# A change to a kernel

A Trainium2 kernel in raw Bass. Each change is traced through the code before it is run; then its result is given, and at the end why.

## The inputs

The reference program's inputs, by name, type and shape:

~~~text
x: float32 [16, 64, 512]
ctx_4096: float32 [16, 64, 512]
pos_BxS2: int32 [16, 64]
mask_BxSxS2_ik0: int32 [16, 64, 64]
L0_attn_mask: int32 [512, 512]
L0_attn_weight: float32 [512, 512]
L0_attn_bias: float32 [512]
L0_xattn_Wq: float32 [512, 4096]
L0_xattn_Wk: float32 [512, 1024]
L0_xattn_Wv: float32 [512, 1024]
L0_xattn_Wo: float32 [4096, 512]
L0_ffn_A: float32 [4, 16, 512]
L0_ffn_B: float32 [4, 512, 16]
L0_ffn_Wr: float32 [4, 512]
~~~

## The kernel

This version passes the check below. Parts that the changes do not touch are left out, as marked.

~~~python
from contextlib import ExitStack
import numpy as np
import concourse.bass as bass
from concourse import mybir
F32 = mybir.dt.float32
F32R = mybir.dt.float32r
I32 = mybir.dt.int32
ALU = mybir.AluOpType
ACT = mybir.ActivationFunctionType
AX = mybir.AxisListType
P = 128
HALF = P // 2
BANK = 512
HEADS, KV_HEADS, HEAD_DIM = 32, 8, 128
GROUP = HEADS // KV_HEADS
MAX_POS = 512
THETA = 10000.0
SPARSE_BLOCK = 32
EXPERTS, RANK = 4, 16
ER = EXPERTS * RANK
LORA_SCALE = 16.0 / 4.0
EPS = 1e-5
MASK_FILL = -1e9 * float(np.sqrt(HEAD_DIM))
NO_CAP = 3.0e38
C_IDENT = 0
C_BLOCKS = C_IDENT + P
C_IOTA = C_BLOCKS + P
C_TRIL = C_IOTA + MAX_POS // P
C_END = C_TRIL + EXPERTS * EXPERTS
C_ALL = C_END + MAX_POS // P * P
# ... lines 31 to 43 left out
def decoder_layer(nc, x, ctx_in, pos, smask, w_mask, w_attn, bias, wq, wk, wv, wo, lora_a, lora_b, w_router,
                  consts, out):
    B, S, E = x.shape
    TOK = B * S
    TILES = TOK // P
    CH = E // P
    UTOK = BANK
    UTILES = UTOK // P
    UB = UTOK // S
    PAIRS = KV_HEADS // 2
    PW = 2 * HEAD_DIM
    HW = GROUP * HEAD_DIM
    UNITS = TOK // UTOK
    assert (B, S, E, UNITS, CH, GROUP) == (16, 64, 512, 2, 4, 4)
    SCORE_SCALE = 1.0 / float(np.sqrt(HEAD_DIM))
# ... lines 59 to 62 left out
    v_dram = nc.dram_tensor("v_scratch", (2, KV_HEADS, P, TILES, HEAD_DIM), F32, kind="Internal").ap()
    with ExitStack() as stack:
        def sb(name, shape, dt=F32):
            return stack.enter_context(nc.sbuf_tensor(name, shape, dt))
        def sem(name):
            return stack.enter_context(nc.semaphore(name))
        bank = [stack.enter_context(nc.psum_tensor(f"bank{i}", [P, BANK], F32)) for i in range(8)]
        QK, SC, TR, WO = bank[0:2], bank[2:4], bank[4:6], bank[6:8]
        RING = [*QK, *WO]
        CTX_T = [*TR, *QK, *WO, *TR]
        W_T = [*TR, *WO]
        SMALL_T = [WO[0], QK[1]]
        LAST_OUT = [*TR, *SC]
        FFN_X = QK
        FFN_MG = [WO[0], SC[0]]
        FFN_GT = [WO[1], SC[1]]
        FFN_Y = [*TR, *TR, *WO, *TR]
        con = sb("con", [P, C_END])
        ident = con[:, C_IDENT:C_BLOCKS]
        xnT_hi = sb("xnT_hi", [P, CH, TOK], F32R)
        xnT_lo = sb("xnT_lo", [P, CH, TOK], F32R)
# ... lines 84 to 92 left out
        wq_hi, wq_lo, wo_hi, wo_lo = (v.rearrange("p a (b n) -> p (a b) n", n=HW) for v in (wq_hi, wq_lo, wo_hi, wo_lo))
        mid_hi = sb("mid_hi", [P, GROUP * UTOK], F32R)
        mid_lo = sb("mid_lo", [P, GROUP * UTOK], F32R)
        half = CH * PW
        wk_hi, wk_lo = (m[:, 0:half].rearrange("p (c n) -> p c n", c=CH) for m in (mid_hi, mid_lo))
        wv_hi, wv_lo = (m[:, half:2 * half].rearrange("p (c n) -> p c n", c=CH) for m in (mid_hi, mid_lo))
        extra_hi, extra_lo = (m[:, half:half + BANK] for m in (mid_hi, mid_lo))
        oT_hi, oT_lo = (m[:, :].rearrange("p (h t) -> p h t", h=GROUP) for m in (mid_hi, mid_lo))
        raw = sb("raw", [P, TILES, E])
        wq_raw, wo_raw = raw[:, 0:CH, :], raw[:, CH:2 * CH, :]
        norm1, norm2 = raw[:, 0:2, :], raw[:, CH:CH + 2, :]
        bias_bc = raw[:, CH + 2, :]
        gmT = raw[0:ER, CH + 3, :]
        q_mem = sb("q_mem", [P, GROUP * UTOK])
        wk_raw = q_mem[:, 0:CH * PW].rearrange("p (c n) -> p c n", c=CH)
        wv_raw = q_mem[:, CH * PW:2 * CH * PW].rearrange("p (c n) -> p c n", c=CH)
        q_rot = q_mem[:, :].rearrange("p (hp b h q) -> p hp b h q", hp=2, b=UB, h=2)
        k_rot = sb("k_rot", [P, KV_HEADS, TOK])
        w_rows = k_rot[:, 4:6, :].rearrange("p a (b n) -> p (a b) n", n=E)
        m_rows = k_rot[:, 6:8, :].rearrange("p a (b n) -> p (a b) n", n=E)
        ffn = k_rot[:, 0:6, :].rearrange("p a (b n) -> p (a b) n", n=E)
        ffn_norm, ffn_xT, ffn_out = ffn[:, 0:4, :], ffn[:, 4:8, :], ffn[:, 8:12, :]
        gated = k_rot[:, 6, 0:UTILES * ER].rearrange("p (i n) -> p i n", i=UTILES)
        rope_tmp = sb("rope_tmp", [P, 4, UTOK])
        swapped, cos_part = rope_tmp[:, 0:2, :], rope_tmp[:, 2:4, :]
        pos_f = rope_tmp[:, 0:2, :].rearrange("p a b -> p (a b)")
        pos_i = rope_tmp[:, 2:4, :].rearrange("p a b -> p (a b)").bitcast(I32)
        onehot = [m[:, :, UTOK:TOK] for m in (xnT_hi, xnT_lo)]
        soft = sb("soft", [P, 4, BANK])
        shifted, probs = soft[:, 0:2, :], soft[:, 2:4, :]
        ar_rows = soft[0:ER + EXPERTS, 2, :]
        b_rows = soft[:, 3, 0:CH * ER].rearrange("p (c r) -> p c r", c=CH)
        late = sb("late", [P, 10 * BANK], F32R)
        wT_hi, wT_lo = (late[:, n * CH * E:(n + 1) * CH * E].rearrange("p (c n) -> p c n", c=CH) for n in range(2))
        table = cap[:, :, :].rearrange("p b k -> p (b k)")[:, 0:BANK]
        xn1T_hi, xn1T_lo = late[:, 8 * BANK:9 * BANK], late[:, 9 * BANK:10 * BANK]
        table_hi, table_lo = xn1T_hi, xn1T_lo
        v_twice = late[:, 0:B * HEAD_DIM].rearrange("p (b d) -> p b d", b=B)
        v_low = late[:, B * HEAD_DIM:(B + TILES) * HEAD_DIM].rearrange("p (t d) -> p t d", t=TILES)
        pT = late[:, 6 * BANK:10 * BANK].rearrange("p (par hp n) -> p par hp n", par=2, hp=2)
        arT = sb("arT", [P, CH, ER + EXPERTS])
        bT = sb("bT", [ER, E])
# ... lines 135 to 155 left out
        d_ident, d_con, d_pos, d_mask, d_w, d_bias, d_cap, d_small = (sem(n) for n in (
            "d_ident", "d_con", "d_pos", "d_mask", "d_w", "d_bias", "d_cap", "d_small"))
# ... lines 158 to 163 left out
        qk_filled, qk_act, qk_dve = sem("qk_filled"), sem("qk_act"), sem("qk_dve")
        block_filled, block_copied = sem("block_filled"), sem("block_copied")
        v_filled, v_act, v_dve = sem("v_filled"), sem("v_act"), sem("v_dve")
        tr_filled, tr_act, tr_dve = sem("tr_filled"), sem("tr_act"), sem("tr_dve")
        wo_filled, x_added = sem("wo_filled"), sem("x_added")
        scores_ready, pT_ready, p_hi, p_lo = sem("scores_ready"), sem("pT_ready"), sem("p_hi"), sem("p_lo")
        o_filled, o_hi, o_lo = sem("o_filled"), sem("o_hi"), sem("o_lo")
        wk_hi_done, wk_split, wv_hi_done, wv_split = (sem(n) for n in ("wk_hi_done", "wk_split", "wv_hi_done", "wv_split"))
        wq_hi_done, wq_split, wo_hi_done, wo_split = (sem(n) for n in ("wq_hi_done", "wq_split", "wo_hi_done", "wo_split"))
        pos_step, hot_done, const_set, cap_step = sem("pos_step"), sem("hot_done"), sem("const_set"), sem("cap_step")
        table_hi_done, table_split = sem("table_hi_done"), sem("table_split")
        small_turned, small_copied = sem("small_turned"), sem("small_copied")
        wv0_hi_done, wv0_split = sem("wv0_hi_done"), sem("wv0_split")
        blocks_reduced, blocks_flagged, w_masked = sem("blocks_reduced"), sem("blocks_flagged"), sem("w_masked")
        ln_stats, ln_aggr, ln_var, ln_rstd, ln_out = (sem(n) for n in ("ln_stats", "ln_aggr", "ln_var", "ln_rstd", "ln_out"))
        biased = sem("biased")
        rope_sin, rotated = sem("rope_sin"), sem("rotated")
        capped, maxed, shift_done, exp_done, summed, inverted, probs_ready = (sem(n) for n in (
            "capped", "maxed", "shift_done", "exp_done", "summed", "inverted", "probs_ready"))
        f_mg, f_logit, f_max, f_cmp, f_centred, f_exp, f_rank, f_chosen, f_sum, f_inv, f_scale, f_gated, f_gT, f_gT_copied, f_y, f_out = (
            sem(n) for n in ("f_mg", "f_logit", "f_max", "f_cmp", "f_centred", "f_exp", "f_rank", "f_chosen",
                             "f_sum", "f_inv", "f_scale", "f_gated", "f_gT", "f_gT_copied", "f_y", "f_out"))
        TR_W = TILES
        TR_SETUP = TR_W + CH
        TR_STAGE1 = TR_SETUP + 4 * PAIRS
        QK_K = UNITS
        QK_Q = QK_K + KV_HEADS * UNITS
        ADDED_1 = TILES
        LAST = KV_HEADS * UNITS - 1
        def norm1_index(p):
            return 0 if isinstance(p, int) and p == 0 else 2 * p - 1
        def norm2_index(p):
            return 2 * PAIRS - 1 if isinstance(p, int) and p == PAIRS - 1 else 2 * p + 2
        def linear_x(p, j):
            if isinstance(p, int) and p == PAIRS - 1 and j == 1:
                return extra_hi, extra_lo
            return xn1T_hi, xn1T_lo
        def v_bank(v):
            return SC[v % 2][:, :].rearrange("p (t g d) -> p t g d", t=2, g=2)
        def v_stage(v, part):
            return soft[:, 2 * (v % 2) + part, :].rearrange("p (g t d) -> p t g d", t=2, g=2)
        def o_bank(b):
            return b[:, :].rearrange("p (i h q) -> p i h q", i=2, h=GROUP)
        def o_view(m, r, par):
            v = m.rearrange("p h (r i par q) -> p r par i h q", r=2, i=2, par=2)
            return v[:, r, par]
        def use_parity(use):
            return use[1] % 2
        def row_half(par):
            return slice(par * HALF, (par + 1) * HALF)
        block = stack.enter_context(nc.Block())
        @block.sync
        def _(sp):
            def load_ctx(n):
                sp.dma_start(raw[:, n, :], ctx_rows[n * P:(n + 1) * P, :]).then_inc(d_ctx[n], 16)
            def load_x(n):
                sp.dma_start(xacc[:, n, :], x_rows[n * P:(n + 1) * P, :]).then_inc(d_x[n], 16)
            def load_pair(dst, src, p, done):
                sp.dma_start(dst, src.rearrange("(c k) n -> k c n", k=P)[:, :, bass.ds(p * PW, PW)]).then_inc(done, 16)
            def load_wq(g):
                sp.dma_start(wq_raw, wq.rearrange("(c k) n -> k c n", k=P)[:, :, bass.ds(g * HW, HW)]).then_inc(d_wq, 16)
            def load_wo(g):
                sp.dma_start(wo_raw, wo[bass.ds(g * HW, HW), :].rearrange("(h d) n -> d h n", d=P)).then_inc(d_wo, 16)
            sp.dma_start(ident, consts[:, C_IDENT:C_BLOCKS]).then_inc(d_ident, 16)
            for n in range(TILES):
                load_ctx(n)
            load_pair(wv_raw, wv, 0, d_wv)
            sp.dma_start(pos_i, pos_row.unsqueeze(0).broadcast_to([P, TOK])).then_inc(d_pos, 16)
            sp.dma_start(con[:, C_BLOCKS:C_END], consts[:, C_BLOCKS:C_END]).then_inc(d_con, 16)
            sp.dma_start(table, consts[:, C_END:C_ALL]).then_inc(d_con, 16)
            sp.dma_start(m_rows.bitcast(I32), w_mask.rearrange("(c p) k -> p c k", p=P)).then_inc(d_mask, 16)
            load_pair(wk_raw, wk, 0, d_wk)
            load_x(0)
            load_x(1)
            sp.dma_start(w_rows, w_attn.rearrange("(c p) k -> p c k", p=P)).then_inc(d_w, 16)
            sp.wait_ge(tr_filled, TILES)
            sp.dma_start(bias_bc, bias.unsqueeze(0).broadcast_to([P, E])).then_inc(d_bias, 16)
            load_x(2)
            load_x(3)
            def store_v(p, v):
                for part, done in enumerate((d_vhi, d_vlo)):
                    sp.wait_ge((v_act, v_dve)[part], 4 * p + v + 1)
                    sp.dma_start(
                        v_dram[part, bass.ds(2 * p, 2), :, 2 * v:2 * v + 2, :].rearrange("g p t d -> p g (t d)"),
                        soft[:, 2 * (v % 2) + part, :].rearrange("p (g n) -> p g n", g=2),
                    ).then_inc(done[v % 2], 16)
            def next_wv(p):
                if isinstance(p, int) and p == 0:
                    sp.wait_ge(wv0_split, CH)
                else:
                    sp.wait_ge(wv_split, p)
                load_pair(wv_raw, wv, p + 1, d_wv)
            def next_wk(p):
                sp.wait_ge(wk_split, p + 1)
                load_pair(wk_raw, wk, p + 1, d_wk)
            next_wv(0)
            store_v(0, 0)
            store_v(0, 1)
            next_wk(0)
            store_v(0, 2)
            store_v(0, 3)
            for n in range(4, TILES):
                load_x(n)
            sp.wait_ge(table_split, 1)
            for h in range(2):
                sp.dma_start(cap[h * HALF:(h + 1) * HALF, :, :].bitcast(I32),
                             smask.rearrange("b q k -> q b k")).then_inc(d_cap, 16)
            store_v(1, 0)
            store_v(1, 1)
            with sp.Fori(1, PAIRS - 1) as p:
# ... lines 274 to 278 left out
                store_v(p + 1, 1)
            sp.wait_ge(tr_filled, TR_SETUP + 4 * (PAIRS - 1) + 2)
            load_wq(0)
            store_v(PAIRS - 1, 2)
            store_v(PAIRS - 1, 3)
            sp.wait_ge(wo_filled, TILES)
            def load_v(g, first=False):
                if not first:
                    sp.wait_ge(o_filled, 4 * g)
# ... lines 288 to 296 left out
            load_v(0, True)
            sp.dma_start(ar_rows[0:ER, :], lora_a.rearrange("e r k -> (e r) k")).then_inc(d_small, 16)
            sp.dma_start(ar_rows[ER:ER + EXPERTS, :], w_router).then_inc(d_small, 16)
            for c in range(CH):
                sp.dma_start(b_rows[:, c, :].rearrange("p (e r) -> p e r", e=EXPERTS),
                             lora_b[:, c * P:(c + 1) * P, :].rearrange("e p r -> p e r")).then_inc(d_small, 16)
            sp.wait_ge(tr_filled, TR_STAGE1)
            load_wo(0)
            def stage2(g):
                sp.wait_ge(wq_split, CH * (g + 1))
                load_wq(g + 1)
                sp.wait_ge(wo_split, GROUP * (g + 1))
                load_wo(g + 1)
                load_v(g + 1)
            with sp.Fori(0, KV_HEADS - 1) as g:
                stage2(g)
            for n in range(TILES):
                sp.wait_ge(f_out, n + 1)
                sp.dma_start(out_rows[n * P:(n + 1) * P, :], ffn_out[:, n % UTILES, :]).then_inc(d_out, 16)
            sp.wait_ge(d_out, 16 * TILES)
        @block.tensor
        def _(pe):
            def mm3(dst, lhs, rhs, first, last):
                pe.matmul(dst, lhs[0], rhs[0], start=first, stop=False)
                pe.matmul(dst, lhs[0], rhs[1], start=False, stop=False)
                return pe.matmul(dst, lhs[1], rhs[0], start=False, stop=last)
            def transpose_tile(dst, rows, n=CH):
                for c in range(n):
                    t = pe.transpose(dst[:, c * P:(c + 1) * P], rows[:, c * P:(c + 1) * P], ident)
                return t
            def project_v(p, v, first=False):
                if not isinstance(p, int) or 4 * p + v >= 2:
                    pe.wait_ge(v_dve, 4 * p + v - 1)
# ... lines 330 to 339 left out
            def transpose_ctx(n):
                pe.wait_ge(d_ctx[n], 16)
                if n >= 6:
                    pe.wait_ge(tr_dve, n - 5)
                transpose_tile(CTX_T[n], raw[:, n, :]).then_inc(tr_filled, 1)
            def rope_table(t):
                pe.wait_ge(hot_done, (t + 1) * (MAX_POS // P))
                for c in range(MAX_POS // P):
                    for part in (table_hi, table_lo):
                        m = pe.matmul(QK[t][:, :], part[:, c * P:(c + 1) * P], onehot[t][:, c, :],
                                      start=(c == 0 and part is table_hi), stop=(c == MAX_POS // P - 1 and part is table_lo))
                m.then_inc(qk_filled, 1)
            for n in range(TILES):
                transpose_ctx(n)
            pe.wait_ge(tr_dve, TILES)
            project_v(0, 0, first=True)
            project_v(0, 1)
# ... lines 357 to 363 left out
            def transpose_w(c):
                pe.wait_ge(w_masked, 1)
                for r in range(CH):
                    m = pe.transpose(W_T[c][:, r * P:(r + 1) * P], w_rows[:, r, c * P:(c + 1) * P], ident)
                m.then_inc(tr_filled, 1)
# ... lines 369 to 378 left out
            def project_k_tile(p, h, t):
                pe.wait_ge(qk_dve, QK_K + 4 * p + 2 * h + t - 1)
                tok = slice(t * UTOK, (t + 1) * UTOK)
                col = slice(h * HEAD_DIM, (h + 1) * HEAD_DIM)
                for c in range(CH):
                    m = mm3(QK[t][:, :], (wk_hi[:, c, col], wk_lo[:, c, col]),
                            (ctxT_hi[:, c, tok], ctxT_lo[:, c, tok]), c == 0, c == CH - 1)
                m.then_inc(qk_filled, 1)
            def project_k(p, h):
                for t in range(UNITS):
                    project_k_tile(p, h, t)
            def project_k0(n):
                project_k_tile(0, n // 2, n % 2)
            def transpose_norm(p, second):
                for j in range(2):
                    k = 4 * p + 2 * second + j
                    pe.wait_ge(ln_out, 2 * (norm2_index(p) if second else norm1_index(p)) + j + 1)
                    pe.wait_ge(tr_dve, TR_W + j + 1 if isinstance(k, int) and k < 2 else TR_SETUP + k - 1)
                    transpose_tile(TR[j], (norm2 if second else norm1)[:, j, :]).then_inc(tr_filled, 1)
            def linear(p, j):
                pe.wait_ge(tr_dve, TR_SETUP + 4 * p + j + 1)
                hi, lo = linear_x(p, j)
                for c in range(CH):
                    cols = slice(c * P, (c + 1) * P)
                    m = mm3(WO[j][:, :], (hi[:, cols], lo[:, cols]),
                            (wT_hi[:, c, :], wT_lo[:, c, :]), c == 0, c == CH - 1)
                m.then_inc(wo_filled, 1)
# ... lines 406 to 453 left out
            def next_q(g, t, h, chunks=range(CH)):
                if chunks[0] == 0:
                    pe.wait_ge(x_added, ADDED_1 + UTILES * (2 * g + t) + h - 3)
                if t == 0 and h == 0 and chunks[0] == 0:
                    pe.wait_ge(tr_dve, TR_SETUP + 4 * PAIRS)
                if t == 0 and h == 1 and chunks[0] == 0:
                    pe.wait_ge(small_copied, 2)
                project_q(1 - t, h, chunks, CH * (g + 1) if t else None)
            def scores(g, u, t):
                for hp in range(2):
                    pe.wait_ge(rotated, QK_Q + GROUP * u + 2 * hp + 2)
                    for b in range(UB):
                        m = pe.matmul(SC[hp][:, b * S:(b + 1) * S], q_rot[:, hp, b, :, :].rearrange("p h q -> p (h q)"),
                                      k_rot[:, bass.ds(g, 1), t * UTOK + b * S:t * UTOK + (b + 1) * S]
                                      .rearrange("p o k -> p (o k)"), start=True, stop=True)
                    m.then_inc(scores_ready, 1)
            def transpose_probs(u):
                for hp in range(2):
                    pe.wait_ge(probs_ready, 2 * u + hp + 1)
                    transpose_tile(SC[hp], probs[:, hp, :]).then_inc(pT_ready, 1)
# ... lines 474 to 492 left out
            def project_out(u, i, dst):
                pe.wait_ge(o_lo, 4 * u + 2 * (i // 2) + 2)
                tok = slice(i * P, (i + 1) * P)
                for h in range(GROUP):
                    m = mm3(dst[:, :], (oT_hi[:, h, tok], oT_lo[:, h, tok]),
                            (wo_hi[:, h, :], wo_lo[:, h, :]), h == 0, h == GROUP - 1)
                m.then_inc(wo_filled, 1)
# ... lines 500 to 509 left out
            def output_tile(g, u, i):
                pe.wait_ge(wo_split, GROUP * (g + 1))
                pe.wait_ge(qk_dve, QK_Q + GROUP * (u + 1) + i + 1)
                project_out(u, i, RING[i])
            def unit(g, t):
                attend(g, t)
                for i in range(UTILES):
                    output_tile(g, 2 * g + t, i)
            for h in range(GROUP):
                if h < 2:
                    pe.wait_ge(qk_dve, QK_Q - 1 + h)
                else:
                    pe.wait_ge(x_added, ADDED_1 - 3 + h)
# ... lines 523 to 528 left out
            attend(KV_HEADS - 1, 0)
            def ffn_transpose(*tiles):
                for n in tiles:
                    pe.wait_ge(ln_out, 4 * PAIRS + n + 1)
                    if n >= 2:
                        pe.wait_ge(tr_act, TR_STAGE1 + n - 1)
                    transpose_tile(FFN_X[n % 2], ffn_norm[:, n % UTILES, :]).then_inc(tr_filled, 1)
            def ffn_down(*tiles):
                for n in tiles:
                    if n == 0:
                        pe.wait_ge(x_added, ADDED_1 + UTILES * LAST - 1)
                    if n == UTILES:
                        pe.wait_ge(x_added, ADDED_1 + UTILES * LAST + 3)
                    pe.wait_ge(tr_act, TR_STAGE1 + n + 1)
                    j = n % UTILES
                    for c in range(CH):
                        m = pe.matmul(FFN_MG[n // UTILES][:, j * P:j * P + ER + EXPERTS],
                                      ffn_xT[:, j, c * P:(c + 1) * P], arT[:, c, :], start=(c == 0), stop=(c == CH - 1))
                    m.then_inc(f_mg, 1)
            def ffn_turn(t):
                pe.wait_ge(f_gated, t + 1)
                pe.wait_ge(x_added, ADDED_1 + UTILES * (LAST + t))
                for j in range(UTILES):
                    m = pe.transpose(FFN_GT[t][0:ER, j * P:(j + 1) * P], gated[:, j, :], ident)
                m.then_inc(f_gT, 1)
            def ffn_up(*tiles):
                for n in tiles:
                    pe.wait_ge(f_gT_copied, n // UTILES + 1)
                    if n < 2:
                        pe.wait_ge(x_added, ADDED_1 + UTILES * LAST + n + 1)
                    elif n < UTILES:
                        pe.wait_ge(f_out, n - 1)
                    elif n >= UTILES + 2:
                        pe.wait_ge(f_out, n - 3)
                    j = n % UTILES
                    pe.matmul(FFN_Y[n][:, :], gmT[:, j * P:(j + 1) * P], bT[:, :], start=True, stop=True).then_inc(f_y, 1)
            def last_out(i):
                project_out(LAST, i, LAST_OUT[i])
            output_tile(KV_HEADS - 1, LAST - 1, 0)
            output_tile(KV_HEADS - 1, LAST - 1, 1)
            pe.wait_ge(o_lo, 4 * (LAST - 1) + 4)
            scores(KV_HEADS - 1, LAST, 1)
            output_tile(KV_HEADS - 1, LAST - 1, 2)
            output_tile(KV_HEADS - 1, LAST - 1, 3)
            transpose_probs(LAST)
            times_v(KV_HEADS - 1, LAST, 1)
            last_out(0)
            ffn_transpose(0, 1)
            last_out(1)
            ffn_transpose(2, 3)
            last_out(2)
            ffn_down(0, 1, 2, 3)
            ffn_transpose(4, 5)
            last_out(3)
            ffn_down(4, 5)
            ffn_transpose(6)
            ffn_turn(0)
            ffn_up(0, 1)
            ffn_down(6)
            ffn_transpose(7)
            ffn_up(2, 3)
            ffn_down(7)
            ffn_turn(1)
            ffn_up(4, 5, 6, 7)
        @block.scalar
        def _(act):
            def copy(dst, src):
                return act.activation(dst, src, ACT.Copy)
            def tok_tile(m, n):
                return m[:, :, bass.ds(n * P, P)]
            def bank_chunks(b):
                return b[:, :].rearrange("p (c t) -> p c t", c=CH)
            def swap_halves(use, src):
                b = use_parity(use)
                act.wait_ge(qk_filled, use[0] + use[1] + 1)
                act.wait_ge(rotated, use[0] + use[1] - 1)
                copy(swapped[0:HALF, b, :], src[HALF:P, :])
                copy(swapped[HALF:P, b, :], src[0:HALF, :]).then_inc(qk_act, 1)
            def v_hi_part(p, v):
                act.wait_ge(v_filled, 4 * p + v + 1)
                if not isinstance(p, int) or 2 * p + v // 2 > 0:
                    act.wait_ge(d_vhi[v % 2], 16 * (2 * p + v // 2))
                copy(v_stage(v, 0).bitcast(F32R), v_bank(v)).then_inc(v_act, 1)
            def ctx_hi(n):
                act.wait_ge(tr_filled, n + 1)
                copy(tok_tile(ctxT_hi, n), bank_chunks(CTX_T[n])).then_inc(tr_act, 1)
            def cosines(t):
                act.wait_ge(qk_filled, t + 1)
                tok = slice(t * UTOK, (t + 1) * UTOK)
                copy(cosT[0:HALF, tok], QK[t][0:HALF, :])
                copy(cosT[HALF:P, tok], QK[t][0:HALF, :]).then_inc(qk_act, 1)
            for n in range(TILES):
                ctx_hi(n)
            act.wait_ge(d_wv, 16)
            for c in range(CH):
                copy(wv_hi[:, c, :], wv_raw[:, c, :]).then_inc(wv0_hi_done, 1)
            v_hi_part(0, 0)
            act.wait_ge(d_con, 32)
            copy(table_hi, table).then_inc(table_hi_done, 1)
            v_hi_part(0, 1)
            act.wait_ge(d_wk, 16)
            copy(wk_hi, wk_raw).then_inc(wk_hi_done, 1)
            v_hi_part(0, 2)
            cosines(0)
            act.wait_ge(block_filled, 1)
            copy(block_on[:, :, :].rearrange("p c b -> p (c b)"), WO[0][:, 0:CH * (E // SPARSE_BLOCK)]).then_inc(block_copied, 1)
            cosines(1)
            v_hi_part(0, 3)
            def weight_hi(c):
                act.wait_ge(tr_filled, TR_W + c + 1)
                copy(wT_hi[:, c, :], W_T[c][:, :]).then_inc(tr_act, 1)
            def small_weights():
                act.wait_ge(small_turned, 1)
                copy(arT[:, :, :], bank_chunks(SMALL_T[0])[:, :, 0:ER + EXPERTS]).then_inc(small_copied, 1)
                act.wait_ge(small_turned, 2)
                copy(bT[:, :], SMALL_T[1][0:ER, :]).then_inc(small_copied, 1)
            def first_norm_hi(p, j):
                act.wait_ge(tr_filled, TR_SETUP + 4 * p + j + 1)
                hi = linear_x(p, j)[0]
                if j and hi is xn1T_hi:
                    act.wait_ge(wo_filled, 2 * p + 1)
                copy(hi, TR[j][:, :]).then_inc(tr_act, 1)
            def round_wk(p):
                act.wait_ge(d_wk, 16 * p + 16)
                act.wait_ge(qk_filled, QK_K + 4 * p)
                copy(wk_hi, wk_raw).then_inc(wk_hi_done, 1)
            def second_norm_hi(p):
                for j in range(2):
                    act.wait_ge(tr_filled, TR_SETUP + 4 * p + 2 + j + 1)
                    copy(tok_tile(xnT_hi, 2 * p + j), bank_chunks(TR[j])).then_inc(tr_act, 1)
            def swap_k(p, h):
                for t in range(UNITS):
                    swap_halves((QK_K + 4 * p, 2 * h + t), QK[t])
            def round_wv(p):
                act.wait_ge(d_wv, 16 * p + 16)
                copy(wv_hi, wv_raw).then_inc(wv_hi_done, 1)
            round_wv(1)
            swap_halves((QK_K, 0), QK[0])
# ... lines 667 to 697 left out
            def round_wq(g):
                act.wait_ge(d_wq, 16 * g + 16)
                act.wait_ge(qk_filled, QK_Q + 2 * GROUP * g)
                for c in range(CH):
                    copy(wq_hi[:, c, :], wq_raw[:, c, :]).then_inc(wq_hi_done, 1)
            def round_wo(g):
                act.wait_ge(d_wo, 16 * g + 16)
                act.wait_ge(wo_filled, TILES * (g + 1))
                for h in range(GROUP):
                    copy(wo_hi[:, h, :], wo_raw[:, h, :]).then_inc(wo_hi_done, 1)
            def swap_q(u, h):
                swap_halves((QK_Q + GROUP * u, h), RING[h])
            def exponentials(u):
                for hp in range(2):
                    act.wait_ge(shift_done, 2 * u + hp + 1)
                    act.activation(shifted[:, hp, :], shifted[:, hp, :], ACT.Exp, scale=SCORE_SCALE).then_inc(exp_done, 1)
            def probs_hi(u, hp):
                act.wait_ge(pT_ready, 2 * u + hp + 1)
                for par in range(2):
                    copy(pT[row_half(par), par, hp, :], SC[hp][row_half(par), :]).then_inc(p_hi, 1)
            def output_hi(u, r):
                act.wait_ge(o_filled, 2 * u + r + 1)
                for par in range(2):
                    copy(o_view(oT_hi, r, par), o_bank((TR, SC)[r][par])).then_inc(o_hi, 1)
            def unit(g, t, more=True):
                u = 2 * g + t
                if t == 0:
# ... lines 725 to 742 left out
                unit(g, 0)
                unit(g, 1)
            unit(KV_HEADS - 1, 0, more=False)
            def ffn_copy_xT(*tiles):
                for n in tiles:
                    act.wait_ge(tr_filled, TR_STAGE1 + n + 1)
                    if n >= UTILES:
                        act.wait_ge(f_mg, n - UTILES + 1)
                    copy(ffn_xT[:, n % UTILES, :], FFN_X[n % 2][:, :]).then_inc(tr_act, 1)
            def ffn_exp(t):
                act.wait_ge(f_centred, t + 1)
                act.activation(g_exp[:, :, :], g_exp[:, :, :], ACT.Exp).then_inc(f_exp, 1)
            def ffn_copy_gT(t):
                act.wait_ge(f_gT, t + 1)
                if t:
                    act.wait_ge(f_y, UTILES)
                copy(gmT, FFN_GT[t][0:ER, :]).then_inc(f_gT_copied, 1)
            exponentials(LAST)
            probs_hi(LAST, 0)
            probs_hi(LAST, 1)
            output_hi(LAST, 0)
            output_hi(LAST, 1)
            ffn_copy_xT(0, 1, 2, 3, 4, 5)
            ffn_exp(0)
            ffn_copy_xT(6)
            ffn_copy_gT(0)
            ffn_copy_xT(7)
            ffn_exp(1)
            ffn_copy_gT(1)
        @block.vector
        def _(dve):
            def tt(dst, a, b, op):
                return dve.tensor_tensor(dst, a, b, op)
            def tok_tile(m, n):
                return m[:, :, bass.ds(n * P, P)]
            def bank_chunks(b):
                return b[:, :].rearrange("p (c t) -> p c t", c=CH)
            def by_batch(a):
                return a.rearrange("p (b k) -> p b k", k=S)
            def lo_part(dst_lo, value, hi):
                return tt(dst_lo, value, hi.bitcast(F32), ALU.subtract)
            def carry_wait():
                dve.memset(tick[:, :], 0.0)
# ... lines 786 to 796 left out
            def layernorm_apply(n, m, rows, dst):
                for j in range(m):
                    dve.wait_ge(ln_rstd, n + j + 1)
                    dve.tensor_scalar(dst(j), rows(j), mean_var[:, j, 0:1], rstd[:, j, :],
                                      ALU.subtract, ALU.mult).then_inc(ln_out, 1)
            def layernorm_pair(pair, rows, dst):
                layernorm_stats(2 * pair, 2, rows)
                layernorm_apply(2 * pair, 2, rows, dst)
            def x_rows_of(p):
                return lambda j: xacc[:, bass.ds(2 * p + j, 1), :].rearrange("p o e -> p (o e)")
            def norm1_of(j):
                return norm1[:, j, :]
            def norm2_of(j):
                return norm2[:, j, :]
            def first_norm(p):
                layernorm_pair(norm1_index(p), x_rows_of(p), norm1_of)
            def v_lo_part(p, v):
                dve.wait_ge(v_act, 4 * p + v + 1)
                if not isinstance(p, int) or 2 * p + v // 2 > 0:
                    dve.wait_ge(d_vlo[v % 2], 16 * (2 * p + v // 2))
                tt(v_stage(v, 1).bitcast(F32R), v_bank(v), v_stage(v, 0), ALU.subtract).then_inc(v_dve, 1)
            def ctx_lo(n):
                dve.wait_ge(tr_act, n + 1)
                lo_part(tok_tile(ctxT_lo, n), bank_chunks(CTX_T[n]), tok_tile(ctxT_hi, n)).then_inc(tr_dve, 1)
            dve.memset(minus_half[:, :], -0.5).then_inc(const_set, 1)
            for n in range(TILES):
                ctx_lo(n)
            for c in range(CH):
                dve.wait_ge(wv0_hi_done, c + 1)
                lo_part(wv_lo[:, c, :], wv_raw[:, c, :], wv_hi[:, c, :]).then_inc(wv0_split, 1)
            dve.wait_ge(d_pos, 16)
            dve.tensor_scalar(pos_f, pos_i, 0.0, float(MAX_POS), ALU.is_lt, ALU.mult).then_inc(pos_step, 1)
# ... lines 829 to 842 left out
            dve.wait_ge(table_hi_done, 1)
            lo_part(table_lo, table, table_hi).then_inc(table_split, 1)
            v_lo_part(0, 1)
            dve.wait_ge(d_mask, 16)
# ... lines 847 to 849 left out
            def sines(t):
                dve.wait_ge(qk_act, t + 1)
                tok = slice(t * UTOK, (t + 1) * UTOK)
                dve.tensor_scalar(sinT[0:HALF, tok], QK[t][HALF:P, :], -1.0, None, ALU.mult).then_inc(rotated, 1)
                dve.tensor_copy(sinT[HALF:P, tok], QK[t][HALF:P, :]).then_inc(qk_dve, 1)
# ... lines 855 to 863 left out
            def weight_lo(c):
                dve.wait_ge(tr_act, TR_W + c + 1)
                lo_part(wT_lo[:, c, :], W_T[c][:, :], wT_hi[:, c, :]).then_inc(tr_dve, 1)
            def rope(use, src, dst, t):
                b = use_parity(use)
# ... lines 869 to 876 left out
            def rope_k(p, h, t):
                dst = k_rot[:, bass.ds(2 * p + h, 1), t * UTOK:(t + 1) * UTOK].rearrange("p o k -> p (o k)")
                rope((QK_K + 4 * p, 2 * h + t), QK[t], by_batch(dst), t)
            def first_norm_lo(p, j):
                dve.wait_ge(tr_act, TR_SETUP + 4 * p + j + 1)
                hi, lo = linear_x(p, j)
                lo_part(lo, TR[j][:, :], hi).then_inc(tr_dve, 1)
            def second_norm_lo(p):
                for j in range(2):
                    dve.wait_ge(tr_act, TR_SETUP + 4 * p + 2 + j + 1)
                    lo_part(tok_tile(xnT_lo, 2 * p + j), bank_chunks(TR[j]), tok_tile(xnT_hi, 2 * p + j)).then_inc(tr_dve, 1)
            def add_linear(p, j):
                rows = x_rows_of(p)(j)
                dve.wait_ge(biased, 2 * p + j + 1)
                dve.wait_ge(wo_filled, 2 * p + j + 1)
                tt(rows, rows, WO[j][:, :], ALU.add).then_inc(x_added, 1)
            def second_norm(p):
                dve.wait_ge(x_added, 2 * p + 2)
                layernorm_pair(norm2_index(p), x_rows_of(p), norm2_of)
# ... lines 896 to 949 left out
            def spread(a):
                return a.unsqueeze(2).broadcast_to([P, UB, S])
            def cap_scores(u, t, hp):
                dve.wait_ge(scores_ready, 2 * u + hp + 1)
                tt(by_batch(shifted[:, hp, :]), by_batch(SC[hp][:, :]), cap[:, t * UB:(t + 1) * UB, :],
                   ALU.min).then_inc(capped, 1)
            def find_max(u, hp):
                dve.wait_ge(capped, 2 * u + hp + 1)
                dve.tensor_reduce(row_max[:, hp, :], by_batch(shifted[:, hp, :]), AX.X, ALU.max).then_inc(maxed, 1)
            def shift(u, hp):
                dve.wait_ge(maxed, 2 * u + hp + 1)
                tt(by_batch(shifted[:, hp, :]), by_batch(shifted[:, hp, :]), spread(row_max[:, hp, :]),
                   ALU.subtract).then_inc(shift_done, 1)
            def shifted_scores(u, t):
                cap_scores(u, t, 0)
                find_max(u, 0)
                cap_scores(u, t, 1)
                shift(u, 0)
                find_max(u, 1)
                shift(u, 1)
# ... lines 970 to 977 left out
            def probs_lo(u, hp):
                for par in range(2):
                    dve.wait_ge(p_hi, 4 * u + 2 * hp + par + 1)
                    lo_part(pT[row_half(1 - par), par, hp, :], SC[hp][row_half(par), :],
                            pT[row_half(par), par, hp, :]).then_inc(p_lo, 1)
            def output_lo(u, r):
                for par in range(2):
                    dve.wait_ge(o_hi, 4 * u + 2 * r + par + 1)
                    lo_part(o_view(oT_lo, r, par), o_bank((TR, SC)[r][par]), o_view(oT_hi, r, par)).then_inc(o_lo, 1)
            def rope_q(u, t, h):
                rope((QK_Q + GROUP * u, h), RING[h], q_rot[:, h // 2, :, h % 2, :], t)
            def add_output(u, t, i, src):
                dve.wait_ge(wo_filled, TILES + UTILES * u + i + 1)
                rows = xacc[:, t * UTILES + i, :]
                tt(rows, rows, src[:, :], ALU.add).then_inc(x_added, 1)
# ... lines 993 to 1005 left out
            def unit(g, t):
                attend(g, t)
                for i in range(UTILES):
                    add_output(2 * g + t, t, i, RING[i])
# ... lines 1010 to 1022 left out
            def ffn_norm_stats(*tiles):
                layernorm_stats(4 * PAIRS + tiles[0], len(tiles), lambda j: xacc[:, tiles[j], :])
            def ffn_norm_apply(*tiles):
                if tiles[0] >= UTILES:
                    dve.wait_ge(tr_filled, TR_STAGE1 + tiles[-1] - UTILES + 1)
                layernorm_apply(4 * PAIRS + tiles[0], len(tiles), lambda j: xacc[:, tiles[j], :],
                                lambda j: ffn_norm[:, tiles[j] % UTILES, :])
            def ffn_gates(t):
                inner = FFN_MG[t][:, :].rearrange("p (i n) -> p i n", i=UTILES)
                def grid(a, axis):
                    return a.unsqueeze(axis).broadcast_to([P, UTILES, EXPERTS, EXPERTS])
                logits, centred, chosen, rank = (a[:, :, :] for a in (logit, g_exp, g_sel, g_rank))
                above, equal = cmp_gt[:, :, :, :], cmp_eq[:, :, :, :]
                dve.wait_ge(f_mg, UTILES * (t + 1))
                dve.tensor_copy(logits, inner[:, :, ER:ER + EXPERTS]).then_inc(f_logit, 1)
                dve.wait_ge(f_logit, t + 1)
                dve.tensor_reduce(g_max[:, :], logits, AX.X, ALU.max).then_inc(f_max, 1)
                tt(equal, grid(logits, 2), grid(logits, 3), ALU.is_equal).then_inc(f_cmp, 1)
                dve.wait_ge(f_max, t + 1)
                tt(centred, logits, g_max[:, :].unsqueeze(2).broadcast_to([P, UTILES, EXPERTS]),
                   ALU.subtract).then_inc(f_centred, 1)
                tt(above, grid(logits, 2), grid(logits, 3), ALU.is_gt)
                dve.wait_ge(f_cmp, 3 * t + 1)
                tt(equal, equal, con[:, C_TRIL:C_END].rearrange("p (e f) -> p e f", e=EXPERTS).unsqueeze(1)
                   .broadcast_to([P, UTILES, EXPERTS, EXPERTS]), ALU.mult).then_inc(f_cmp, 1)
                dve.wait_ge(f_cmp, 3 * t + 2)
                tt(above, above, equal, ALU.add).then_inc(f_cmp, 1)
                dve.wait_ge(f_cmp, 3 * t + 3)
                dve.tensor_reduce(rank, above, AX.X, ALU.add).then_inc(f_rank, 1)
                dve.wait_ge(f_exp, t + 1)
                dve.wait_ge(f_rank, t + 1)
                dve.scalar_tensor_tensor(out=chosen, in0=rank, scalar=1.5, in1=centred,
                                         op0=ALU.is_lt, op1=ALU.mult).then_inc(f_chosen, 1)
                dve.wait_ge(f_chosen, t + 1)
                if t:
                    dve.wait_ge(f_gT, t)
                tt(gated.rearrange("p i (e r) -> p i e r", e=EXPERTS),
                   inner[:, :, 0:ER].rearrange("p i (e r) -> p i e r", e=EXPERTS),
                   chosen.unsqueeze(3).broadcast_to([P, UTILES, EXPERTS, RANK]), ALU.mult).then_inc(f_gated, 1)
                dve.tensor_reduce(g_sum[:, :], chosen, AX.X, ALU.add).then_inc(f_sum, 1)
                dve.wait_ge(f_sum, t + 1)
                dve.reciprocal(g_inv[:, :], g_sum[:, :]).then_inc(f_inv, 1)
                dve.wait_ge(f_inv, t + 1)
                dve.tensor_scalar(g_scale[:, t * UTILES:(t + 1) * UTILES], g_inv[:, :], LORA_SCALE, None, ALU.mult).then_inc(f_scale, 1)
            def ffn_result(n):
                dve.wait_ge(f_y, n + 1)
                dve.wait_ge(f_scale, n // UTILES + 1)
                if n >= UTILES:
                    dve.wait_ge(d_out, 16 * UTILES)
                dve.scalar_tensor_tensor(out=ffn_out[:, n % UTILES, :], in0=FFN_Y[n][:, :], scalar=g_scale[:, n:n + 1],
                                         in1=xacc[:, n, :], op0=ALU.mult, op1=ALU.add).then_inc(f_out, 1)
            def add_last(i):
                add_output(LAST, 1, i, LAST_OUT[i])
            shifted_scores(LAST, 1)
            normalise(LAST, 0)
            normalise(LAST, 1)
            add_output(LAST - 1, 0, 2, RING[2])
# ... lines 1080 to 1090 left out
            add_last(1)
            dve.wait_ge(x_added, ADDED_1 + UTILES * LAST + 2)
            ffn_norm_stats(4, 5)
            ffn_norm_apply(4, 5)
            add_last(2)
            dve.wait_ge(x_added, ADDED_1 + UTILES * LAST + 3)
            ffn_norm_stats(6)
            ffn_norm_apply(6)
            ffn_gates(0)
            add_last(3)
            dve.wait_ge(x_added, ADDED_1 + UTILES * LAST + 4)
            ffn_norm_stats(7)
            ffn_norm_apply(7)
            for n in range(UTILES):
                ffn_result(n)
            ffn_gates(1)
            for n in range(UTILES, TILES):
                ffn_result(n)
        @block.gpsimd
        def _(pool):
            def lo_part(dst_lo, value, hi):
                return pool.tensor_tensor(dst_lo, value, hi.bitcast(F32), ALU.subtract)
            def inverse_std_tiles(n, m):
                for j in range(m):
                    pool.wait_ge(ln_var, n + j + 1)
                    pool.tensor_tensor(rstd[:, j, :], var_eps[:, j, :], minus_half[:, :], ALU.pow).then_inc(ln_rstd, 1)
            def inverse_std(pair):
                inverse_std_tiles(2 * pair, 2)
            def split_wk(p):
                pool.wait_ge(wk_hi_done, p + 1)
                lo_part(wk_lo, wk_raw, wk_hi).then_inc(wk_split, 1)
            def add_bias(p):
                for j in range(2):
                    pool.wait_ge(ln_out, 2 * norm1_index(p) + j + 1)
                    rows = xacc[:, bass.ds(2 * p + j, 1), :].rearrange("p o e -> p (o e)")
                    pool.tensor_tensor(rows, rows, bias_bc, ALU.add).then_inc(biased, 1)
            def split_wv(p):
                pool.wait_ge(wv_hi_done, p)
                lo_part(wv_lo, wv_raw, wv_hi).then_inc(wv_split, 1)
            split_wk(0)
            pool.wait_ge(const_set, 1)
            pool.wait_ge(d_w, 16)
            pool.wait_ge(blocks_flagged, 1)
            w_blocks = w_rows.rearrange("p c (b k) -> p (c b) k", k=SPARSE_BLOCK)
            pool.tensor_tensor(w_blocks, w_blocks, block_sum[:, :, :].rearrange("p c b -> p (c b)").unsqueeze(2)
                               .broadcast_to([P, CH * (E // SPARSE_BLOCK), SPARSE_BLOCK]), ALU.mult).then_inc(w_masked, 1)
            inverse_std(norm1_index(0))
            split_wv(1)
            pool.wait_ge(d_bias, 16)
            add_bias(0)
            inverse_std(norm1_index(1))
            add_bias(1)
            inverse_std(norm2_index(0))
            with pool.Fori(1, PAIRS - 1) as p:
                split_wk(p)
                inverse_std(norm1_index(p + 1))
                add_bias(p + 1)
                inverse_std(norm2_index(p))
                split_wv(p + 1)
            split_wk(PAIRS - 1)
            def split_wq(g):
                for c in range(CH):
                    pool.wait_ge(wq_hi_done, CH * g + c + 1)
                    lo_part(wq_lo[:, c, :], wq_raw[:, c, :], wq_hi[:, c, :]).then_inc(wq_split, 1)
            def split_wo(g):
                for h in range(GROUP):
                    pool.wait_ge(wo_hi_done, GROUP * g + h + 1)
                    lo_part(wo_lo[:, h, :], wo_raw[:, h, :], wo_hi[:, h, :]).then_inc(wo_split, 1)
            split_wq(0)
            inverse_std(norm2_index(PAIRS - 1))
            with pool.Fori(0, KV_HEADS - 1) as g:
                split_wo(g)
                split_wq(g + 1)
            split_wo(KV_HEADS - 1)
            for first, count in ((0, 2), (2, 2), (4, 2), (6, 1), (7, 1)):
                inverse_std_tiles(4 * PAIRS + first, count)
INPUTS = ["x", "ctx_4096", "pos_BxS2", "mask_BxSxS2_ik0", "L0_attn_mask", "L0_attn_weight", "L0_attn_bias",
          "L0_xattn_Wq", "L0_xattn_Wk", "L0_xattn_Wv", "L0_xattn_Wo", "L0_ffn_A", "L0_ffn_B", "L0_ffn_Wr"]
def kernel(**inputs):
    import concourse.bacc as bacc
    from concourse.bass_utils import run_bass_kernel_spmd
    nc = bacc.Bacc("TRN2", target_bir_lowering=False, num_devices=1)
    arrays, args = {}, []
    for name in INPUTS:
        a = np.ascontiguousarray(inputs[name])
        arrays[f"in_{name}"] = a
        args.append(nc.dram_tensor(f"in_{name}", a.shape, mybir.dt.from_np(a.dtype), kind="ExternalInput").ap())
    arrays["in_constants"] = shape_constants()
    args.append(nc.dram_tensor("in_constants", (P, C_ALL), F32, kind="ExternalInput").ap())
    out = nc.dram_tensor("out_y", tuple(inputs["x"].shape), F32, kind="ExternalOutput").ap()
# ... lines 1181 to 1184 left out
~~~

## The check

Each version is built for the chip and then run in the instruction-level simulator with its race detector on. The run must end, and the outputs must be finite and agree with the reference within bounds. A version can fail by a data race, a semaphore race, a deadlock, NaN or inf, wrong values, a read of memory that it has not written, or a refusal by the build. The simulator fills memory that was never written with NaN and refuses most reads of bytes that still belong to an earlier tile. The race detector takes semaphore waits and drains, with what follows from them, as order. Queue order serves between TensorE's matmuls and transposes, except in the row-tile case below; on another engine it does not order a compute instruction's write after an earlier compute instruction's read, whatever the distance. It also counts as data races, when nothing orders them, two engines on one PSUM bank and 32-partition quadrant, reads included; two matmuls from different row tiles of one tiling mode into one bank and quadrant; and two Pool instructions in which different Q7 cores both read or both write the same 16 partitions, the cores being counted from each operand's start partition. A wait on an engine's compute instruction covers its earlier compute instructions. Most reads of SBUF or PSUM bytes last written under another tensor's name are refused, padding included.

## Change 1, to the kernel above

~~~diff
--- before.py
+++ after.py
@@ -102,7 +102,6 @@
         wq_raw, wo_raw = raw[:, 0:CH, :], raw[:, CH:2 * CH, :]
         norm1, norm2 = raw[:, 0:2, :], raw[:, CH:CH + 2, :]
         bias_bc = raw[:, CH + 2, :]
-        gmT = raw[0:ER, CH + 3, :]
         q_mem = sb("q_mem", [P, GROUP * UTOK])
         wk_raw = q_mem[:, 0:CH * PW].rearrange("p (c n) -> p c n", c=CH)
         wv_raw = q_mem[:, CH * PW:2 * CH * PW].rearrange("p (c n) -> p c n", c=CH)
@@ -117,6 +116,8 @@
         swapped, cos_part = rope_tmp[:, 0:2, :], rope_tmp[:, 2:4, :]
         pos_f = rope_tmp[:, 0:2, :].rearrange("p a b -> p (a b)")
         pos_i = rope_tmp[:, 2:4, :].rearrange("p a b -> p (a b)").bitcast(I32)
+        gm_split = xnT_hi[:, 0, 0:UTOK]
+        b_twice, b_low = xnT_hi[:, 1, 0:E], xnT_lo[0:ER, 0, 0:E]
         onehot = [m[:, :, UTOK:TOK] for m in (xnT_hi, xnT_lo)]
         soft = sb("soft", [P, 4, BANK])
         shifted, probs = soft[:, 0:2, :], soft[:, 2:4, :]
@@ -173,6 +174,7 @@
         pos_step, hot_done, const_set, cap_step = sem("pos_step"), sem("hot_done"), sem("const_set"), sem("cap_step")
         table_hi_done, table_split = sem("table_hi_done"), sem("table_split")
         small_turned, small_copied = sem("small_turned"), sem("small_copied")
+        b_hi_done, b_split = sem("b_hi_done"), sem("b_split")
         wv0_hi_done, wv0_split = sem("wv0_hi_done"), sem("wv0_split")
         blocks_reduced, blocks_flagged, w_masked = sem("blocks_reduced"), sem("blocks_flagged"), sem("w_masked")
         ln_stats, ln_aggr, ln_var, ln_rstd, ln_out = (sem(n) for n in ("ln_stats", "ln_aggr", "ln_var", "ln_rstd", "ln_out"))
@@ -180,9 +182,9 @@
         rope_sin, rotated = sem("rope_sin"), sem("rotated")
         capped, maxed, shift_done, exp_done, summed, inverted, probs_ready = (sem(n) for n in (
             "capped", "maxed", "shift_done", "exp_done", "summed", "inverted", "probs_ready"))
-        f_mg, f_logit, f_max, f_cmp, f_centred, f_exp, f_rank, f_chosen, f_sum, f_inv, f_scale, f_gated, f_gT, f_gT_copied, f_y, f_out = (
+        f_mg, f_logit, f_max, f_cmp, f_centred, f_exp, f_rank, f_chosen, f_sum, f_inv, f_scale, f_gated, f_gT, f_gT_hi, f_gT_lo, f_y, f_out = (
             sem(n) for n in ("f_mg", "f_logit", "f_max", "f_cmp", "f_centred", "f_exp", "f_rank", "f_chosen",
-                             "f_sum", "f_inv", "f_scale", "f_gated", "f_gT", "f_gT_copied", "f_y", "f_out"))
+                             "f_sum", "f_inv", "f_scale", "f_gated", "f_gT", "f_gT_hi", "f_gT_lo", "f_y", "f_out"))
         TR_W = TILES
         TR_SETUP = TR_W + CH
         TR_STAGE1 = TR_SETUP + 4 * PAIRS
@@ -233,13 +235,6 @@
             sp.dma_start(table, consts[:, C_END:C_ALL]).then_inc(d_con, 16)
             sp.dma_start(m_rows.bitcast(I32), w_mask.rearrange("(c p) k -> p c k", p=P)).then_inc(d_mask, 16)
             load_pair(wk_raw, wk, 0, d_wk)
-            load_x(0)
-            load_x(1)
-            sp.dma_start(w_rows, w_attn.rearrange("(c p) k -> p c k", p=P)).then_inc(d_w, 16)
-            sp.wait_ge(tr_filled, TILES)
-            sp.dma_start(bias_bc, bias.unsqueeze(0).broadcast_to([P, E])).then_inc(d_bias, 16)
-            load_x(2)
-            load_x(3)
             def store_v(p, v):
                 for part, done in enumerate((d_vhi, d_vlo)):
                     sp.wait_ge((v_act, v_dve)[part], 4 * p + v + 1)
@@ -256,9 +251,15 @@
             def next_wk(p):
                 sp.wait_ge(wk_split, p + 1)
                 load_pair(wk_raw, wk, p + 1, d_wk)
+            store_v(0, 0)
+            sp.dma_start(w_rows, w_attn.rearrange("(c p) k -> p c k", p=P)).then_inc(d_w, 16)
+            load_x(0)
+            load_x(1)
+            store_v(0, 1)
+            sp.dma_start(bias_bc, bias.unsqueeze(0).broadcast_to([P, E])).then_inc(d_bias, 16)
+            load_x(2)
+            load_x(3)
             next_wv(0)
-            store_v(0, 0)
-            store_v(0, 1)
             next_wk(0)
             store_v(0, 2)
             store_v(0, 3)
@@ -553,7 +554,8 @@
                 m.then_inc(f_gT, 1)
             def ffn_up(*tiles):
                 for n in tiles:
-                    pe.wait_ge(f_gT_copied, n // UTILES + 1)
+                    pe.wait_ge(b_split, 1)
+                    pe.wait_ge(f_gT_lo, n // 2 + 1)
                     if n < 2:
                         pe.wait_ge(x_added, ADDED_1 + UTILES * LAST + n + 1)
                     elif n < UTILES:
@@ -561,7 +563,9 @@
                     elif n >= UTILES + 2:
                         pe.wait_ge(f_out, n - 3)
                     j = n % UTILES
-                    pe.matmul(FFN_Y[n][:, :], gmT[:, j * P:(j + 1) * P], bT[:, :], start=True, stop=True).then_inc(f_y, 1)
+                    cols = slice(j * P, (j + 1) * P)
+                    pe.matmul(FFN_Y[n][:, :], gm_split[:, cols], b_twice, start=True, stop=False)
+                    pe.matmul(FFN_Y[n][:, :], gm_split[0:ER, cols], b_low, start=False, stop=True).then_inc(f_y, 1)
             def last_out(i):
                 project_out(LAST, i, LAST_OUT[i])
             output_tile(KV_HEADS - 1, LAST - 1, 0)
@@ -580,14 +584,15 @@
             ffn_down(0, 1, 2, 3)
             ffn_transpose(4, 5)
             last_out(3)
+            ffn_turn(0)
             ffn_down(4, 5)
             ffn_transpose(6)
-            ffn_turn(0)
-            ffn_up(0, 1)
+            ffn_up(0)
+            ffn_transpose(7)
             ffn_down(6)
-            ffn_transpose(7)
+            ffn_up(1)
+            ffn_down(7)
             ffn_up(2, 3)
-            ffn_down(7)
             ffn_turn(1)
             ffn_up(4, 5, 6, 7)
         @block.scalar
@@ -752,11 +757,14 @@
             def ffn_exp(t):
                 act.wait_ge(f_centred, t + 1)
                 act.activation(g_exp[:, :, :], g_exp[:, :, :], ACT.Exp).then_inc(f_exp, 1)
-            def ffn_copy_gT(t):
+            def ffn_gT_hi(t):
                 act.wait_ge(f_gT, t + 1)
                 if t:
                     act.wait_ge(f_y, UTILES)
-                copy(gmT, FFN_GT[t][0:ER, :]).then_inc(f_gT_copied, 1)
+                copy(gm_split[0:ER, :], FFN_GT[t][0:ER, :]).then_inc(f_gT_hi, 1)
+            act.wait_ge(qk_filled, QK_Q + GROUP * (LAST + 1))
+            copy(b_twice[0:ER, :], bT[:, :])
+            copy(b_twice[ER:P, :], bT[:, :]).then_inc(b_hi_done, 1)
             exponentials(LAST)
             probs_hi(LAST, 0)
             probs_hi(LAST, 1)
@@ -764,11 +772,10 @@
             output_hi(LAST, 1)
             ffn_copy_xT(0, 1, 2, 3, 4, 5)
             ffn_exp(0)
-            ffn_copy_xT(6)
-            ffn_copy_gT(0)
-            ffn_copy_xT(7)
+            ffn_gT_hi(0)
+            ffn_copy_xT(6, 7)
             ffn_exp(1)
-            ffn_copy_gT(1)
+            ffn_gT_hi(1)
         @block.vector
         def _(dve):
             def tt(dst, a, b, op):
@@ -1064,6 +1071,11 @@
                 dve.reciprocal(g_inv[:, :], g_sum[:, :]).then_inc(f_inv, 1)
                 dve.wait_ge(f_inv, t + 1)
                 dve.tensor_scalar(g_scale[:, t * UTILES:(t + 1) * UTILES], g_inv[:, :], LORA_SCALE, None, ALU.mult).then_inc(f_scale, 1)
+            def ffn_gT_lo(t):
+                dve.wait_ge(f_gT_hi, t + 1)
+                for i in range(2):
+                    cols = slice(i * 2 * P, (i + 1) * 2 * P)
+                    lo_part(gm_split[ER:P, cols], FFN_GT[t][0:ER, cols], gm_split[0:ER, cols]).then_inc(f_gT_lo, 1)
             def ffn_result(n):
                 dve.wait_ge(f_y, n + 1)
                 dve.wait_ge(f_scale, n // UTILES + 1)
@@ -1100,10 +1112,13 @@
             add_last(3)
             dve.wait_ge(x_added, ADDED_1 + UTILES * LAST + 4)
             ffn_norm_stats(7)
+            ffn_gT_lo(0)
             ffn_norm_apply(7)
-            for n in range(UTILES):
+            ffn_result(0)
+            ffn_gates(1)
+            for n in range(1, UTILES):
                 ffn_result(n)
-            ffn_gates(1)
+            ffn_gT_lo(1)
             for n in range(UTILES, TILES):
                 ffn_result(n)
         @block.gpsimd
@@ -1162,6 +1177,8 @@
                 split_wo(g)
                 split_wq(g + 1)
             split_wo(KV_HEADS - 1)
+            pool.wait_ge(b_hi_done, 1)
+            lo_part(b_low, bT[:, :], b_twice[0:ER, :]).then_inc(b_split, 1)
             for first, count in ((0, 2), (2, 2), (4, 2), (6, 1), (7, 1)):
                 inverse_std_tiles(4 * PAIRS + first, count)
 INPUTS = ["x", "ctx_4096", "pos_BxS2", "mask_BxSxS2_ik0", "L0_attn_mask", "L0_attn_weight", "L0_attn_bias",
~~~

### Trace

1. Hunks in diff order.
 - The `gmT` view of `raw[0:ER, CH+3]` goes.
 - New views `gm_split` = xnT_hi[:,0,0:512], `b_twice` = xnT_hi[:,1,0:512] and `b_low` = xnT_lo[0:64,0,0:512], all F32R.
 - Semaphores: `b_hi_done`, `b_split`, `f_gT_hi` and `f_gT_lo` come in, `f_gT_copied` goes.
 - SP: the loads of x 0-3, w_rows and bias_bc move behind `store_v(0,0)` and `store_v(0,1)`; `sp.wait_ge(tr_filled, TILES)` goes; `next_wv(0)` now follows both stores.
 - PE: `ffn_up` becomes two matmuls with new waits, and the tail is reordered.
 - ACT: `b_twice` copies, `ffn_gT_hi`, reordered tail.
 - DVE: `ffn_gT_lo`; `ffn_gates(1)` moves behind `ffn_result(0)`.
 - Pool: `lo_part(b_low, ...)` before the last inverse_std loop.

2. Removed wait. bias_bc is raw[:,6,:], which ctx transpose 6 reads. Can the bias DMA now overtake that read? The DMA follows `store_v(0,1)`, which waits v_act >= 2 and v_dve >= 2. `v_hi_part(0,1)` waits v_filled >= 2, which comes from PE's `project_v(0,1)`, after all eight `transpose_ctx`. The Trainium skill's TensorE page says matmuls complete in program order, so v_filled 2 covers the transpose. The new wait implies the removed one, for x tiles 2 and 3 as well.

3. Can the moved SP loads deadlock? `store_v(0,0)` needs v_act 1 and v_dve 1. ACT reaches `v_hi_part(0,0)` with d_ctx and d_wv, both issued earlier on SP; `v_hi_part(0,1)` adds d_con 32, also earlier. DVE needs wv0_hi_done, d_pos and table_hi_done up to the printed `v_lo_part(0,1)`. Lines 829 to 842 are left out. A complete first layernorm cannot sit there: its apply needs ln_rstd from Pool, Pool first waits `blocks_flagged`, and the mask that feeds those flags is waited for only after `v_lo_part(0,1)`. Statistics alone in those lines could not be excluded, but nothing printed places them there. Pool's d_w wait comes after `split_wk(0)`, and SP's `next_wk(0)` needs only that split. The w_rows load is issued before `next_wk(0)`, so no printed cycle exists.

4. First write of `b_twice`. ACT waits `qk_filled` >= QK_Q + 4*16 = QK_Q + 64. qk_filled gets 2 from the tables, 32 from K and 64 from Q, so this is the final value and every `project_q` has read xnT_hi and xnT_lo. Is it reachable there? `swap_q` waits qk_filled and feeds the ropes for LAST. No `swap_q` is printed after `unit(KV_HEADS - 1, 0, more=False)`, and `exponentials(LAST)` follows the new wait, so PE's LAST projections are already served without anything ACT does later. It does not block for ever.

5. ACT reads bT, which ACT itself wrote. Queue order alone is not enough on ACT. PE's `next_q` has `pe.wait_ge(small_copied, 2)` before a `project_q`, and ACT's qk_filled wait covers that matmul. Hence bT's write is ordered through PE.

6. Pool's `b_low`: reads bT and b_twice[0:64], writes xnT_lo[0:64,0,0:512]. `b_hi_done` sits on the second copy, which covers the first, and ACT had waited for the last projection, so xnT_lo's readers are done too. All three operands start at partition 0, so core k keeps its own partitions. The later reader waits `pe.wait_ge(b_split, 1)`. No PSUM operand is involved.

7. `gm_split` for t=0. `ffn_turn(0)` fills WO[1] after f_gated 1 and x_added 8+60, the last add of unit 14 that read that bank. ACT waits f_gT 1 and writes rows 0-63. DVE waits f_gT_hi 1, then reads WO[1][0:64] and rows 0-63 and writes rows 64-127 in two halves of 256 columns. ACT and DVE therefore do not meet in bank 7. DVE has one PSUM input and one SBUF input, and its output at partition 64 has the same form as `probs_lo`.

8. `ffn_up` counts: n//2+1 gives 1,1,2,2,3,3,4,4, and each `ffn_gT_lo` adds 2. up(0) and up(1) read columns 0-255, the first half; up(2) and up(3) read 256-511. The products are (hi+lo)*b_hi plus hi*b_low. The first matmul uses 128 rows, b_hi being repeated below ER; the second uses rows 0-63 with start=False in the same bank and columns. Could they race as different row tiles? One spans all 128 rows and the other lies inside it, so they are not two row tiles of one tiling mode, and TensorE order serves.

9. Tail run by hand. DVE `ffn_gates(0)` needs f_mg 4 (down 0-3) and f_exp 1. exp(0) follows copy_xT(5), which needs T(5), which PE issues before last_out(3); T(4,5) needs ln_out through tile 5, applied before gates(0). So turn(0) gets f_gated 1. DVE then does add_last(3), stats(7), gT_lo(0). ACT's gT_hi(0) precedes copy_xT(6, 7), so DVE's wait is met with turn(0) done. down(4,5) need tr_act +5,+6 and add_last(2), and all are met. T(6) needs ln_out of tile 6, already applied. up(0) gets f_gT_lo 1.
 T(7) needs apply(7), which waits tr_filled TR_STAGE1+4 and comes right after gT_lo(0). down(6) needs ACT's copy 6. up(1) has its half. down(7) needs copy 7. up(2) needs f_out 1, from result(0) placed before gates(1), with f_y 1 already there. up(3) needs f_out 2 from result(1), behind gates(1); gates(1) needs f_mg 8, given by down(7) ahead of up(2), and f_exp 2. It proceeds. f_y reaches 4, then turn(1), gT_hi(1), gT_lo(1) after result(3), up(4..7). No circular wait appears.

10. Does gates(1) overwrite scratch (logit, g_exp, g_sel, g_rank, g_sum) still being read by gates(0)? result(0) waits f_scale 1, on the last instruction of gates(0), and comes first. That wait covers the earlier reads. `gated` has its own f_gT 1.

11. Second fill of gm_split. ACT's gT_hi(1) waits f_y 4, so PE has read all of t=0; PE had waited f_gT_lo 2, so DVE's read of rows 0-63 is also past. gT_lo(1) follows f_gT_hi 2, which inherits that order for rows 64-127.

12. Output banks: FFN_Y[4] is WO[0], read by gates(0), and FFN_Y[5] is WO[1], read by gT_hi(0) and gT_lo(0); f_gT_lo 3 covers both. FFN_Y[6] and [7] reuse TR after f_out 3 and 4, matching results 2 and 3. FFN_GT[1] is SC[1], with x_added 72 after add_last(3). No bank has two engines unordered.

13. Builder matters: both matmuls take F32R operands written as F32R by ACT, DVE and Pool. The views reuse existing tensors, under the same tensor names; three net semaphores are added.

14. Weighing: the riskiest new access is ACT's rewrite of gm_split rows 0-63 for t=1, against PE's and DVE's reads, closed by `act.wait_ge(f_y, UTILES)` together with `pe.wait_ge(f_gT_lo, n // 2 + 1)`. The remaining doubt is the left-out DVE lines in step 3. No printed line leads to a failure, so a pass is forecast.

Verdict before the run: it passes the check (chance of passing: 86 in 100).

### Result

The version passed the check.

## Why change 1 passed

A near version failed with a data race:

~~~text
PsumBankConflict: PSUM bank conflict (core 0): DVE READ(bank7) and the earlier Activation READ(bank7) both use PSUM bank 7, partitions 0-31, and nothing orders them: the earlier instruction is Activation instruction #458 and engine DVE is only synchronized with Activation instructions through #457.
Prior Instruction I-2470 : ACT Activation out=[dt.float32r@xnT_hi_set+256:[[4096, 64], [1, 256]]] in=[dt.float32@bank7_set+256:[[512, 64], [1, 256]], 0, 1, 0] func=ActivationFunctionType.Copy  update:S[f_gT_hi]++1
[cut]
~~~

From that version to this one:

~~~diff
--- before.py
+++ after.py
@@ -762,7 +762,5 @@
                 if t:
                     act.wait_ge(f_y, UTILES)
-                for i in range(2):
-                    cols = slice(i * 2 * P, (i + 1) * 2 * P)
-                    copy(gm_split[0:ER, cols], FFN_GT[t][0:ER, cols]).then_inc(f_gT_hi, 1)
+                copy(gm_split[0:ER, :], FFN_GT[t][0:ER, :]).then_inc(f_gT_hi, 1)
             act.wait_ge(qk_filled, QK_Q + GROUP * (LAST + 1))
             copy(b_twice[0:ER, :], bT[:, :])
@@ -1075,7 +1073,7 @@
                 dve.tensor_scalar(g_scale[:, t * UTILES:(t + 1) * UTILES], g_inv[:, :], LORA_SCALE, None, ALU.mult).then_inc(f_scale, 1)
             def ffn_gT_lo(t):
+                dve.wait_ge(f_gT_hi, t + 1)
                 for i in range(2):
                     cols = slice(i * 2 * P, (i + 1) * 2 * P)
-                    dve.wait_ge(f_gT_hi, 2 * t + i + 1)
                     lo_part(gm_split[ER:P, cols], FFN_GT[t][0:ER, cols], gm_split[0:ER, cols]).then_inc(f_gT_lo, 1)
             def ffn_result(n):
~~~

The place most easily broken is bank 7, `FFN_GT[0]` = `WO[1]`. ACT reads it to write the rounded rows of `gm_split`, and DVE reads the same bank, same partitions, to form the low rows. The rule comes from the check's text and the message: two engines on one PSUM bank and 32-partition quadrant, reads included, need an order. The Trainium skill's PSUM page says the same of the chip, by bank and quadrant and not by address.

This version keeps it right by one whole copy, `copy(gm_split[0:ER, :], FFN_GT[t][0:ER, :]).then_inc(f_gT_hi, 1)`, and one wait ahead of both DVE halves, `dve.wait_ge(f_gT_hi, t + 1)`. ACT's last read of that bank for the turn is over before DVE's first.

The near version copied in two halves and waited `2 * t + i + 1`, so DVE's first half needed only ACT's first copy. ACT's second copy, still reading bank 7 at columns 256 to 511 (`bank7_set+256`), had no order with it. The message says this: the earlier instruction is Activation #458, and DVE is synchronized only through #457. The columns were disjoint, but the bank was not. That DVE's read was its first half is likely; the cut message does not print it.

The trace in hindsight. The forecast was right. Step 7 decided it: DVE waits `f_gT_hi` 1, given by ACT's only read of `WO[1]` in that turn, so "ACT and DVE therefore do not meet in bank 7"; steps 11 and 12 carry this to the second turn and the output banks. Step 13's "three net semaphores are added" is right: `b_hi_done`, `b_split`, `f_gT_hi` and `f_gT_lo` come and `f_gT_copied` goes, four less one. Step 4's "32 from K" is false: K gives `KV_HEADS * UNITS` = 16, so the wait is for 2 + 16 + 64 = 82, which is still the final value, and the step's conclusion holds. The pass settles the doubt of step 3 about left-out DVE lines, as far as deadlock goes.

To carry over. When two engines split one PSUM result into high and low parts by column halves, check that the second engine's first wait covers every access of the first engine to that bank and quadrant, not only the matching columns.
